# A change to a kernel

A Trainium2 kernel in raw Bass. Each change is traced through the code before it is run; then its result is given, and at the end why.

## The inputs

From the reference program:

~~~python
kernel_name = 'mk_adaln_ffn_d1_seqx_r8_fa1f01'
~~~

The reference program's inputs, by name, type and shape:

~~~text
x: float32 [128, 32, 512]
cond_128: float32 [128, 128]
L0_cond_W0: float32 [128, 128]
L0_cond_b0: float32 [128]
L0_cond_W1: float32 [128, 128]
L0_cond_b1: float32 [128]
L0_cond_W2: float32 [128, 8]
L0_cond_b2: float32 [8]
L0_cond_weight: float32 [8, 32, 32, 1]
L0_cond_bias_k: float32 [8, 32]
L0_ffn_W_base: float32 [512, 512]
L0_ffn_gate_W: float32 [8, 512]
L0_ffn_A: float32 [8, 8, 512]
L0_ffn_B: float32 [8, 512, 8]
~~~

## The kernel

This version passes the check below.

~~~python
import concourse.bass as bass
from concourse import mybir
from contextlib import ExitStack
def adaln_moe_ffn_kernel(nc, x, cond, w0, b0, w1, b1, w2, b2, mix_w, mix_b, w_base, gate_w, lora_a, lora_b, out):
    f32, f32r = mybir.dt.float32, mybir.dt.float32r
    ALU = mybir.AluOpType
    ACT = mybir.ActivationFunctionType
    AX = mybir.AxisListType
    P = 128
    BATCH, CH, D = x.shape
    K = mix_w.shape[0]
    E, R, _ = lora_a.shape
    ER = E * R
    GA = ER + E
    SPT = P // CH
    TILES = BATCH // SPT
    C = D // P
    SLOTS = 4
    GROUPS = TILES // SLOTS
    QUAD = 32
    PARTS = P // QUAD
    HALF = D // 2
    WIDE = D + GA
    LOW = -3.0e38
    OPB = P // CH
    BLOCKS = CH // OPB
    x_tiles = x.rearrange("(t s) c d -> t (s c) d", s=SPT)
    out_tiles = out.rearrange("(t s) c d -> t (s c) d", s=SPT)
    ctx = ExitStack()
    with ctx:
        def sb(name, shape, dt=f32):
            return ctx.enter_context(nc.sbuf_tensor(name, shape, dt))
        def sem(name):
            return ctx.enter_context(nc.semaphore(name))
        ident = sb("ident", [P, P])
        ones = sb("ones", [P, P])
        ones_r = sb("ones_r", [P, P], f32r)
        cond_sb = sb("cond_sb", [P, P])
        condT = sb("condT", [P, P])
        w0_sb = sb("w0_sb", [P, P])
        w1_sb = sb("w1_sb", [P, P])
        w2_sb = sb("w2_sb", [P, K])
        b0_col = sb("b0_col", [P, 1])
        b1_col = sb("b1_col", [P, 1])
        b2_row = sb("b2_row", [1, K])
        h1T = sb("h1T", [P, P])
        h2T = sb("h2T", [P, P])
        att_max = sb("att_max", [P, 1])
        att_neg = sb("att_neg", [P, 1])
        att_exp = sb("att_exp", [P, K])
        att_sum = sb("att_sum", [P, 1])
        att_inv = sb("att_inv", [P, 1])
        att = sb("att", [P, K])
        att_parts = sb("att_parts", [P, PARTS, QUAD])
        attT = sb("attT", [P, BATCH], f32r)
        mix_raw = sb("mix_raw", [P, CH + 1, CH])
        mix_parts = sb("mix_parts", [P, CH + 1, CH], f32r)
        agg_nat = sb("agg_nat", [P, CH + 1, CH])
        warm = sb("warm", [P, 1])
        agg_bd = sb("agg_bd", [P, TILES, SPT, CH])
        agg_b = sb("agg_b", [P, TILES])
        w_nat = sb("w_nat", [P, C, D])
        wT_hi = sb("wT_hi", [P, C, WIDE], f32r)
        wT_lo = sb("wT_lo", [P, C, WIDE], f32r)
        ga_nat = sb("ga_nat", [GA, D])
        b_nat = sb("b_nat", [P, C, ER])
        b_twice = sb("b_twice", [P, C, 2, ER])
        bT_hi = sb("bT_hi", [P, D], f32r)
        bT_lo = sb("bT_lo", [P, D], f32r)
        w_sum = sb("w_sum", [P, D])
        ga_sum = sb("ga_sum", [P, GA])
        x_sb = sb("x_sb", [P, SLOTS, D])
        xb = sb("xb", [P, SLOTS, D])
        xb_part = sb("xb_part", [P, 2, D])
        y_hi = sb("y_hi", [P, 2, C, P], f32r)
        y_lo = sb("y_lo", [P, 2, C, P], f32r)
        ga = sb("ga", [P, GA + 6])
        top8 = sb("top8", [P, 8])
        taken = sb("taken", [P, 8])
        rest = sb("rest", [P, E + 6])
        chosen = sb("chosen", [P, E])
        gap = sb("gap", [P, 2, E])
        gap_exp = sb("gap_exp", [P, 2, E])
        gate = sb("gate", [P, E])
        gate_total = sb("gate_total", [P, 1])
        gate_inv = sb("gate_inv", [P, 1])
        hs = sb("hs", [P, ER])
        hs_parts = sb("hs_parts", [P, 2, 2, ER])
        hsT = sb("hsT", [P, 2, P], f32r)
        o_sb = sb("o_sb", [P, SLOTS, D])
        ps = ctx.enter_context(nc.psum_tensor("ps", [P, 8, 512], f32))
        YT, HT, OA, OB = 0, 2, 4, 6
        ident_ready, ones_ready = sem("ident_ready"), sem("ones_ready")
        raw_zeroed, bd_zeroed, warm_ready = sem("raw_zeroed"), sem("bd_zeroed"), sem("warm_ready")
        fill_step = sem("fill_step")
        cond_in, w0_in, w1_in, w2_in = sem("cond_in"), sem("w0_in"), sem("w1_in"), sem("w2_in")
        mixb_in, b0_in, b1_in, b2_in = sem("mixb_in"), sem("b0_in"), sem("b1_in"), sem("b2_in")
        mix_in, ga_in, b_in = sem("mix_in"), sem("ga_in"), sem("b_in")
        w_in = [sem(f"w_in{a}") for a in range(C)]
        mix_hi_ready, mix_parted, mixb_ready = sem("mix_hi_ready"), sem("mix_parted"), sem("mixb_ready")
        condT_ps, condT_ready = sem("condT_ps"), sem("condT_ready")
        h_ps, h_ready = sem("h_ps"), sem("h_ready")
        logits_ps, att_step, att_exp_ready = sem("logits_ps"), sem("att_step"), sem("att_exp_ready")
        att_ready, attT_ps, attT_ready = sem("att_ready"), sem("attT_ps"), sem("attT_ready")
        wT_ps, w_hi_ready, w_lo_ready = sem("wT_ps"), sem("w_hi_ready"), sem("w_lo_ready")
        gaT_ps, ga_hi_ready, ga_lo_ready = sem("gaT_ps"), sem("ga_hi_ready"), sem("ga_lo_ready")
        b_copied, bT_ps, b_hi_ready, b_lo_ready = sem("b_copied"), sem("bT_ps"), sem("b_hi_ready"), sem("b_lo_ready")
        nat_ps, nat_by_act, nat_by_dve = sem("nat_ps"), sem("nat_by_act"), sem("nat_by_dve")
        aggT_ps, agg_by_act, agg_by_dve = sem("aggT_ps"), sem("agg_by_act"), sem("agg_by_dve")
        aggb_ps, aggb_ready = sem("aggb_ps"), sem("aggb_ready")
        wsum_ps, wsum_ready, gasum_ps, gasum_ready = sem("wsum_ps"), sem("wsum_ready"), sem("gasum_ps"), sem("gasum_ready")
        x_in = [sem(f"x_in{k}") for k in range(SLOTS)]
        stored = [sem(f"stored{k}") for k in range(SLOTS)]
        mixed = sem("mixed")
        yhi_ready, ylo_ready = sem("yhi_ready"), sem("ylo_ready")
        ga_done = sem("ga_done")
        gate_step = sem("gate_step")
        gap_ready, gap_exp_ready = sem("gap_ready"), sem("gap_exp_ready")
        hs_ready, hsT_ps, hsT_ready = sem("hs_ready"), sem("hsT_ps"), sem("hsT_ready")
        lora_done, half_ready, out_ready = sem("lora_done"), sem("half_ready"), sem("out_ready")
        xb_step, xb_ready = sem("xb_step"), sem("xb_ready")
        hs_step = sem("hs_step")
        LINKS = 8
        block = ctx.enter_context(nc.Block())
        @block.sync
        def _(sp):
            sp.dma_start(cond_sb[:], cond).then_inc(cond_in, 16)
            sp.dma_start(w0_sb[:], w0).then_inc(w0_in, 16)
            sp.dma_start(w1_sb[:], w1).then_inc(w1_in, 16)
            sp.dma_start(w2_sb[:], w2).then_inc(w2_in, 16)
            sp.wait_ge(raw_zeroed, 1)
            for q in range(PARTS):
                rows = slice(q * QUAD, q * QUAD + K)
                sp.dma_start(mix_raw[rows, 0:CH, :], mix_w.rearrange("k o i a -> k o (i a)")).then_inc(mix_in, 16)
            for a in range(C):
                sp.dma_start(w_nat[:, a], w_base[a * P:(a + 1) * P, :]).then_inc(w_in[a], 16)
            for q in range(PARTS):
                sp.dma_start(mix_raw[q * QUAD:q * QUAD + K, CH, :], mix_b).then_inc(mixb_in, 16)
            for a in range(C):
                sp.dma_start(b_nat[:, a].rearrange("p (e r) -> p e r", e=E),
                             lora_b.rearrange("e (a p) r -> a p e r", p=P)[a]).then_inc(b_in, 16)
            for k in range(SLOTS):
                sp.dma_start(x_sb[:, k], x_tiles[k]).then_inc(x_in[k], 16)
            def step(t, k, first, last, turn):
                if not first:
                    sp.wait_ge(out_ready, t)
                    sp.dma_start(out_tiles[t - 1], o_sb[:, (k - 1) % SLOTS]).then_inc(stored[(k - 1) % SLOTS], 16)
                if not turn:
                    sp.wait_ge(mixed, t + 1)
                    sp.wait_ge(xb_ready, t + 1)
                    sp.dma_start(x_sb[:, k], x_tiles[t + SLOTS]).then_inc(x_in[k], 16)
            for k in range(SLOTS):
                step(k, k, k == 0, False, False)
            with sp.Fori(1, GROUPS - 1) as g:
                for k in range(SLOTS):
                    step(g * SLOTS + k, k, False, False, False)
            for k in range(SLOTS):
                step((GROUPS - 1) * SLOTS + k, k, False, k == SLOTS - 1, True)
            sp.wait_ge(half_ready, TILES)
            sp.dma_start(out_tiles[TILES - 1][:, HALF:D], o_sb[:, SLOTS - 1, HALF:D]).then_inc(stored[SLOTS - 1], 16)
            sp.wait_ge(out_ready, TILES)
            sp.dma_start(out_tiles[TILES - 1][:, 0:HALF], o_sb[:, SLOTS - 1, 0:HALF]).then_inc(stored[SLOTS - 1], 16)
            for k in range(SLOTS - 1):
                sp.wait_ge(stored[k], 16 * GROUPS)
            sp.wait_ge(stored[SLOTS - 1], 16 * (GROUPS + 1))
        @block.gpsimd
        def _(pool):
            nc.gpsimd.memset(ident[:], 0.0).then_inc(fill_step, 1)
            pool.dma_start(b0_col[:], b0.rearrange("(p a) -> p a", a=1)).then_inc(b0_in, 16)
            pool.wait_ge(fill_step, 1)
            nc.gpsimd.affine_select(out=ident[:], in_=ident[:], compare_op=ALU.not_equal, fill=1.0, base=0,
                                    pattern=[[-1, P]], channel_multiplier=1).then_inc(ident_ready, 1)
            pool.dma_start(b1_col[:], b1.rearrange("(p a) -> p a", a=1)).then_inc(b1_in, 16)
            pool.dma_start(b2_row[:], b2.rearrange("(a k) -> a k", a=1)).then_inc(b2_in, 16)
            nc.gpsimd.memset(ones[:], 1.0).then_inc(ones_ready, 1)
            nc.gpsimd.memset(att_parts[:], 0.0).then_inc(ones_ready, 1)
            nc.gpsimd.memset(ones_r[:].bitcast(f32), 1.0).then_inc(ones_ready, 1)
            pool.dma_start(ga_nat[0:ER, :], lora_a.rearrange("e r d -> (e r) d")).then_inc(ga_in, 16)
            pool.dma_start(ga_nat[ER:GA, :], gate_w).then_inc(ga_in, 16)
            half = TILES // 2
            nc.gpsimd.memset(agg_bd[:, half:TILES], 0.0).then_inc(bd_zeroed, 1)
            pool.wait_ge(mixb_in, 16 * PARTS)
            nc.gpsimd.tensor_copy(mix_parts[:, CH], mix_raw[:, CH]).then_inc(fill_step, 1)
            pool.wait_ge(fill_step, 2)
            los = slice(P // 2, P)
            nc.gpsimd.tensor_tensor(mix_parts[los, CH], mix_raw[los, CH], mix_parts[los, CH].bitcast(f32),
                                    ALU.subtract).then_inc(mixb_ready, 1)
            pool.wait_ge(mixb_ready, 1)
            nc.gpsimd.memset(ga[:], LOW).then_inc(ones_ready, 1)
            nc.gpsimd.memset(taken[:], LOW).then_inc(ones_ready, 1)
            pool.wait_ge(b_in, 16 * C)
            nc.gpsimd.tensor_copy(b_twice[:, :, 0], b_nat[:]).then_inc(b_copied, 1)
            nc.gpsimd.tensor_copy(b_twice[:, :, 1], b_nat[:]).then_inc(b_copied, 1)
            pool.wait_ge(wsum_ready, 1)
            pool.wait_ge(aggb_ready, SPT)
            def step(t, k, turn, peeled):
                pool.wait_ge(x_in[k], 16 * turn + 16)
                nc.gpsimd.tensor_tensor(xb_part[:, k % 2], w_sum[:],
                                        agg_b[:, bass.ds(t, 1)].to_broadcast([P, D]), ALU.mult).then_inc(xb_step, 1)
                pool.wait_ge(xb_step, t + 1)
                if not peeled:
                    pool.wait_ge(out_ready, t - SLOTS + 1)
                nc.gpsimd.tensor_tensor(xb[:, k], xb_part[:, k % 2], x_sb[:, k], ALU.add).then_inc(xb_ready, 1)
            for k in range(SLOTS):
                step(k, k, 0, True)
            with pool.Fori(1, GROUPS) as g:
                for k in range(SLOTS):
                    step(g * SLOTS + k, k, g, False)
        def agg_pieces(o, bank):
            half = BLOCKS // 2
            for s in range(SPT):
                src = ps[o * CH:(o + 1) * CH, 6 + bank, :].rearrange("p (j t s) -> p s t j", s=SPT, t=TILES)[:, s]
                dst = agg_bd[s * CH:(s + 1) * CH, :, s, :] \
                    .rearrange("p t (j o) -> p o t j", o=OPB)[:, o, :, bank * half:(bank + 1) * half]
                yield dst, src
        @block.scalar
        def _(act):
            act.wait_ge(warm_ready, 1)
            nc.scalar.activation(warm[:], warm[:], ACT.Gelu)
            def w_hi(a):
                act.wait_ge(wT_ps, a + 1)
                nc.scalar.activation(wT_hi[:, :, a * P:(a + 1) * P], ps[:, 2 + a % 2, :].rearrange("p (c n) -> p c n", c=C),
                                     ACT.Copy).then_inc(w_hi_ready, 1)
            act.wait_ge(h_ps, 1)
            act.wait_ge(b0_in, 16)
            nc.scalar.activation(h1T[:], ps[:, 0, P:2 * P], ACT.Gelu, bias=b0_col[:]).then_inc(h_ready, 1)
            act.wait_ge(h_ps, 2)
            act.wait_ge(b1_in, 16)
            nc.scalar.activation(h2T[:], ps[:, 0, 2 * P:3 * P], ACT.Gelu, bias=b1_col[:]).then_inc(h_ready, 1)
            act.wait_ge(att_step, 2)
            nc.scalar.activation(att_exp[:], ps[:, 0, 3 * P:3 * P + K], ACT.Exp, bias=att_neg[:],
                                 accum_out=att_sum[:]).then_inc(att_exp_ready, 1)
            w_hi(0)
            w_hi(1)
            act.wait_ge(nat_ps, 1)
            nc.scalar.copy(agg_nat[:, 0:CH // 2].rearrange("p o i -> p (o i)"), ps[:, 4, :]).then_inc(nat_by_act, 1)
            act.wait_ge(nat_ps, 3)
            nc.scalar.copy(agg_nat[:, CH], ps[:, 0, P:P + CH]).then_inc(nat_by_act, 1)
            act.wait_ge(gaT_ps, 1)
            nc.scalar.activation(wT_hi[:, :, D:WIDE], ps[:, 1, 0:C * GA].rearrange("p (c n) -> p c n", c=C),
                                 ACT.Copy).then_inc(ga_hi_ready, 1)
            act.wait_ge(bd_zeroed, 2)
            for bank in range(2):
                act.wait_ge(aggT_ps, bank + 1)
                for o in (2, 3):
                    for dst, src in agg_pieces(o, bank):
                        nc.scalar.copy(dst, src).then_inc(agg_by_act, 1)
            w_hi(2)
            w_hi(3)
            act.wait_ge(aggb_ps, 1)
            for s in range(SPT):
                nc.scalar.copy(agg_b[s * CH:(s + 1) * CH, :], ps[0:CH, 4, 256:256 + BATCH]
                                      .rearrange("p (t s) -> p s t", s=SPT)[:, s]).then_inc(aggb_ready, 1)
            def yhi(t, k):
                act.wait_ge(mixed, t + 1)
                nc.scalar.activation(y_hi[:, k % 2], ps[:, YT + k % 2, :].rearrange("p (c n) -> p c n", c=C),
                                     ACT.Copy).then_inc(yhi_ready, 1)
            def copy_hsT(t, k):
                act.wait_ge(hsT_ps, t + 1)
                nc.scalar.activation(hsT[:, k % 2], ps[:, HT, 0:P], ACT.Copy, scale=2.0).then_inc(hsT_ready, 1)
            yhi(0, 0)
            yhi(1, 1)
            act.wait_ge(bT_ps, 1)
            nc.scalar.activation(bT_hi[:], ps[:, 5, :], ACT.Copy).then_inc(b_hi_ready, 1)
            act.wait_ge(gasum_ps, 1)
            nc.scalar.activation(ga_sum[:], ps[:, 2, P:P + GA], ACT.Copy).then_inc(gasum_ready, 1)
            act.wait_ge(wsum_ps, 1)
            nc.scalar.activation(w_sum[:], ps[:, 3, :], ACT.Copy).then_inc(wsum_ready, 1)
            def step(t, k, first, last):
                if not first:
                    copy_hsT(t - 1, (k - 1) % SLOTS)
                act.wait_ge(gap_ready, t + 1)
                nc.scalar.activation(gap_exp[:, k % 2], gap[:, k % 2], ACT.Exp).then_inc(gap_exp_ready, 1)
                if not last:
                    yhi(t + 2, k)
            for k in range(SLOTS):
                step(k, k, k == 0, False)
            with act.Fori(1, GROUPS - 1) as g:
                for k in range(SLOTS):
                    step(g * SLOTS + k, k, False, False)
            for k in range(SLOTS):
                step((GROUPS - 1) * SLOTS + k, k, False, k >= SLOTS - 2)
            copy_hsT(TILES - 1, SLOTS - 1)
        @block.vector
        def _(dve):
            nc.vector.memset(warm[:], 0.0).then_inc(warm_ready, 1)
            nc.vector.memset(mix_raw[:], 0.0).then_inc(raw_zeroed, 1)
            half = TILES // 2
            nc.vector.memset(agg_bd[:, 0:half // 2], 0.0)
            dve.wait_ge(condT_ps, 1)
            nc.vector.tensor_copy(condT[:], ps[:, 0, 0:P]).then_inc(condT_ready, 1)
            nc.vector.memset(agg_bd[:, half // 2:half], 0.0).then_inc(bd_zeroed, 1)
            def w_lo(a):
                dve.wait_ge(w_hi_ready, a + 1)
                cols = slice(a * P, (a + 1) * P)
                nc.vector.tensor_tensor(wT_lo[:, :, cols], ps[:, 2 + a % 2, :].rearrange("p (c n) -> p c n", c=C),
                                        wT_hi[:, :, cols].bitcast(f32), ALU.subtract).then_inc(w_lo_ready, 1)
            dve.wait_ge(mix_in, 16 * PARTS)
            nc.vector.tensor_copy(mix_parts[:, 0:CH], mix_raw[:, 0:CH]).then_inc(mix_hi_ready, 1)
            dve.wait_ge(mix_hi_ready, 1)
            los, half = slice(P // 2, P), CH // 2
            nc.vector.tensor_tensor(mix_parts[los, 0:half], mix_raw[los, 0:half], mix_parts[los, 0:half].bitcast(f32),
                                    ALU.subtract).then_inc(mix_parted, 1)
            dve.wait_ge(logits_ps, 1)
            nc.vector.reduce_max(att_max[:], ps[:, 0, 3 * P:3 * P + K], AX.X).then_inc(att_step, 1)
            dve.wait_ge(att_step, 1)
            nc.vector.tensor_scalar(att_neg[:], att_max[:], -1.0, None, ALU.mult).then_inc(att_step, 1)
            nc.vector.tensor_tensor(mix_parts[los, half:CH], mix_raw[los, half:CH], mix_parts[los, half:CH].bitcast(f32),
                                    ALU.subtract).then_inc(mix_parted, 1)
            dve.wait_ge(att_exp_ready, 1)
            nc.vector.reciprocal(att_inv[:], att_sum[:]).then_inc(att_step, 1)
            dve.wait_ge(att_step, 3)
            nc.vector.tensor_scalar(att[:], att_exp[:], att_inv[:], None, ALU.mult).then_inc(att_step, 1)
            dve.wait_ge(att_step, 4)
            dve.wait_ge(ones_ready, 2)
            pairs = att_parts[:].rearrange("p (a h) n -> p a h n", h=2)
            twice = att[:].rearrange("p (a n) -> p a n", a=1).to_broadcast([P, 2, K])
            nc.vector.tensor_copy(pairs[:, :, 0, 0:K].bitcast(f32r), twice).then_inc(att_step, 1)
            dve.wait_ge(att_step, 5)
            nc.vector.tensor_tensor(pairs[:, :, 1, 0:K], twice, pairs[:, :, 0, 0:K], ALU.subtract).then_inc(att_ready, 1)
            dve.wait_ge(attT_ps, 1)
            nc.vector.tensor_copy(attT[:], ps[:, 0, 0:BATCH]).then_inc(attT_ready, 1)
            w_lo(0)
            dve.wait_ge(nat_ps, 2)
            nc.vector.tensor_copy(agg_nat[:, CH // 2:CH].rearrange("p o i -> p (o i)"), ps[:, 5, :]).then_inc(nat_by_dve, 1)
            w_lo(1)
            dve.wait_ge(ga_hi_ready, 1)
            nc.vector.tensor_tensor(wT_lo[:, :, D:WIDE], ps[:, 1, 0:C * GA].rearrange("p (c n) -> p c n", c=C),
                                    wT_hi[:, :, D:WIDE].bitcast(f32), ALU.subtract).then_inc(ga_lo_ready, 1)
            dve.wait_ge(bd_zeroed, 2)
            for bank in range(2):
                dve.wait_ge(aggT_ps, bank + 1)
                for o in (0, 1):
                    for dst, src in agg_pieces(o, bank):
                        nc.vector.tensor_copy(dst, src).then_inc(agg_by_dve, 1)
            w_lo(2)
            w_lo(3)
            def ylo(t, k):
                dve.wait_ge(yhi_ready, t + 1)
                nc.vector.tensor_tensor(y_lo[:, k % 2], ps[:, YT + k % 2, :].rearrange("p (c n) -> p c n", c=C),
                                        y_hi[:, k % 2].bitcast(f32), ALU.subtract).then_inc(ylo_ready, 1)
            def link(ins, t, n):
                ins.then_inc(gate_step, 1)
                dve.wait_ge(gate_step, LINKS * t + n)
            def choose(t, k):
                bank, gp = OB + k % 2, k % 2
                scalar = agg_b[:, bass.ds(t, 1)]
                dve.wait_ge(ga_done, t + 1)
                link(nc.vector.scalar_tensor_tensor(
                    out=ga[:, ER:GA], in0=ga_sum[:, ER:GA], scalar=scalar,
                    in1=ps[:, bank, HALF + ER:HALF + GA], op0=ALU.mult, op1=ALU.add), t, 1)
                nc.vector.scalar_tensor_tensor(
                    out=ga[:, 0:ER], in0=ga_sum[:, 0:ER], scalar=scalar,
                    in1=ps[:, bank, HALF:HALF + ER], op0=ALU.mult, op1=ALU.add).then_inc(gate_step, 1)
                link(nc.vector.max(top8[:], ga[:, ER:GA]), t, 3)
                link(nc.vector.tensor_copy(taken[:, 0:2], top8[:, 0:2]), t, 4)
                nc.vector.tensor_scalar(gap[:, gp], ga[:, ER:GA], top8[:, 0:1], None, ALU.subtract).then_inc(gap_ready, 1)
                link(nc.vector.match_replace(rest[:], taken[:], ga[:, ER:GA + 6], LOW), t, 5)
                nc.vector.tensor_tensor(chosen[:], rest[:, 0:E], ga[:, ER:GA], ALU.not_equal).then_inc(gate_step, 1)
            def scale(t, k):
                gp = k % 2
                dve.wait_ge(gate_step, LINKS * t + 6)
                dve.wait_ge(gap_exp_ready, t + 1)
                link(nc.vector.scalar_tensor_tensor(out=gate[:], in0=gap_exp[:, gp], scalar=1.0, in1=chosen[:],
                                                    op0=ALU.mult, op1=ALU.mult, accum_out=gate_total[:]), t, 7)
                link(nc.vector.reciprocal(gate_inv[:], gate_total[:]), t, 8)
                nc.vector.scalar_tensor_tensor(
                    out=hs[:].rearrange("p (e r) -> p e r", e=E), in0=ga[:, 0:ER].rearrange("p (e r) -> p e r", e=E),
                    scalar=gate_inv[:], in1=gate[:].rearrange("p (e a) -> p e a", a=1).to_broadcast([P, E, R]),
                    op0=ALU.mult, op1=ALU.mult).then_inc(hs_step, 1)
                dve.wait_ge(hs_step, 2 * t + 1)
                nc.vector.tensor_copy(hs_parts[:, gp, 0].bitcast(f32r), hs[:]).then_inc(hs_step, 1)
                dve.wait_ge(hs_step, 2 * t + 2)
                nc.vector.tensor_tensor(hs_parts[:, gp, 1], hs[:], hs_parts[:, gp, 0], ALU.subtract).then_inc(hs_ready, 1)
            def finish(t, k, turn, peeled):
                dve.wait_ge(lora_done, 2 * t + 1)
                dve.wait_ge(xb_ready, t + 1)
                if not peeled:
                    dve.wait_ge(stored[k], 16 * turn)
                nc.vector.tensor_tensor(o_sb[:, k, HALF:D], ps[:, OB + k % 2, 0:HALF], xb[:, k, HALF:D],
                                        ALU.add).then_inc(half_ready, 1)
                dve.wait_ge(lora_done, 2 * t + 2)
                nc.vector.tensor_tensor(o_sb[:, k, 0:HALF], ps[:, OA + k % 2, 0:HALF], xb[:, k, 0:HALF],
                                        ALU.add).then_inc(out_ready, 1)
            ylo(0, 0)
            ylo(1, 1)
            dve.wait_ge(b_hi_ready, 1)
            nc.vector.tensor_tensor(bT_lo[:], ps[:, 5, :], bT_hi[:].bitcast(f32), ALU.subtract).then_inc(b_lo_ready, 1)
            dve.wait_ge(gasum_ready, 1)
            dve.wait_ge(aggb_ready, SPT)
            dve.wait_ge(ones_ready, 5)
            def step(t, k, turn, first, last, peeled):
                choose(t, k)
                if last and k == SLOTS - 1:
                    scale(t, k)
                if not first:
                    back = 1 if k == 0 else 0
                    finish(t - 1, (k - 1) % SLOTS, turn - back, peeled)
                if not (last and k == SLOTS - 1):
                    scale(t, k)
                if not last:
                    ylo(t + 2, k)
            for k in range(SLOTS):
                step(k, k, 0, k == 0, False, True)
            for k in range(SLOTS):
                step(SLOTS + k, k, 1, False, False, k == 0)
            with dve.Fori(2, GROUPS - 1) as g:
                for k in range(SLOTS):
                    step(g * SLOTS + k, k, g, False, False, False)
            for k in range(SLOTS):
                step((GROUPS - 1) * SLOTS + k, k, GROUPS - 1, False, k >= SLOTS - 2, False)
            finish(TILES - 1, SLOTS - 1, GROUPS - 1, False)
        @block.tensor
        def _(pe):
            def turn_w(a):
                pe.wait_ge(w_in[a], 16)
                if a >= 2:
                    pe.wait_ge(w_lo_ready, a - 1)
                for c in range(C):
                    last = nc.tensor.transpose(ps[:, 2 + a % 2, c * P:(c + 1) * P], w_nat[:, a, c * P:(c + 1) * P],
                                               ident[:])
                last.then_inc(wT_ps, 1)
            pe.wait_ge(ident_ready, 1)
            pe.wait_ge(cond_in, 16)
            nc.tensor.transpose(ps[:, 0, 0:P], cond_sb[:], ident[:]).then_inc(condT_ps, 1)
            pe.wait_ge(condT_ready, 1)
            pe.wait_ge(w0_in, 16)
            nc.tensor.matmul(ps[:, 0, P:2 * P], w0_sb[:], condT[:], start=True, stop=True).then_inc(h_ps, 1)
            pe.wait_ge(h_ready, 1)
            pe.wait_ge(w1_in, 16)
            nc.tensor.matmul(ps[:, 0, 2 * P:3 * P], w1_sb[:], h1T[:], start=True, stop=True).then_inc(h_ps, 1)
            pe.wait_ge(h_ready, 2)
            pe.wait_ge(w2_in, 16)
            pe.wait_ge(b2_in, 16)
            pe.wait_ge(ones_ready, 1)
            nc.tensor.matmul(ps[:, 0, 3 * P:3 * P + K], h2T[:], w2_sb[:], start=True, stop=False)
            nc.tensor.matmul(ps[:, 0, 3 * P:3 * P + K], ones[0:1, :], b2_row[:], start=False, stop=True).then_inc(logits_ps, 1)
            turn_w(0)
            turn_w(1)
            pe.wait_ge(att_ready, 1)
            nc.tensor.transpose(ps[:, 0, 0:BATCH], att_parts[:].rearrange("p a n -> p (a n)"), ident[:]).then_inc(attT_ps, 1)
            pe.wait_ge(attT_ready, 1)
            pe.wait_ge(mix_parted, 2)
            half = CH // 2
            nc.tensor.matmul(ps[:, 4, :], attT[:], mix_parts[:, 0:half].rearrange("p o i -> p (o i)"),
                             start=True, stop=True).then_inc(nat_ps, 1)
            nc.tensor.matmul(ps[:, 5, :], attT[:], mix_parts[:, half:CH].rearrange("p o i -> p (o i)"),
                             start=True, stop=True).then_inc(nat_ps, 1)
            pe.wait_ge(mixb_ready, 1)
            nc.tensor.matmul(ps[:, 0, P:P + CH], attT[:], mix_parts[:, CH], start=True, stop=True).then_inc(nat_ps, 1)
            pe.wait_ge(ga_in, 32)
            for c in range(C):
                last = nc.tensor.transpose(ps[:, 1, c * GA:(c + 1) * GA], ga_nat[:, c * P:(c + 1) * P],
                                           ident[0:GA, 0:GA])
            last.then_inc(gaT_ps, 1)
            for j in range(BLOCKS):
                if j == 0:
                    pe.wait_ge(nat_by_act, 1)
                if j == BLOCKS // 2:
                    pe.wait_ge(nat_by_dve, 1)
                last = nc.tensor.transpose(ps[:, 6 + j // 4, (j % 4) * P:(j % 4 + 1) * P],
                                           agg_nat[:, j * OPB:(j + 1) * OPB].rearrange("p o i -> p (o i)"), ident[:])
                if (j + 1) % (BLOCKS // 2) == 0:
                    last.then_inc(aggT_ps, 1)
            pe.wait_ge(nat_by_act, 2)
            nc.tensor.transpose(ps[0:CH, 4, 256:256 + BATCH], agg_nat[:, CH], ident[:]).then_inc(aggb_ps, 1)
            turn_w(2)
            turn_w(3)
            pe.wait_ge(b_copied, 2)
            for a in range(C):
                last = nc.tensor.transpose(ps[:, 5, a * P:(a + 1) * P], b_twice[:, a].rearrange("p h n -> p (h n)"), ident[:])
            last.then_inc(bT_ps, 1)
            def mix(t, k, turn):
                pe.wait_ge(x_in[k], 16 * turn + 16)
                rhs = agg_bd[:].rearrange("p t s o -> p t (s o)")[:, bass.ds(t, 1), :].rearrange("p t n -> p (t n)")
                for c in range(C):
                    last = nc.tensor.matmul(ps[:, YT + k % 2, c * P:(c + 1) * P], x_sb[:, k, c * P:(c + 1) * P],
                                            rhs, start=True, stop=True)
                last.then_inc(mixed, 1)
            def base(t, k, out, cols, terms=range(3)):
                for term in terms:
                    if term == 2:
                        pe.wait_ge(ylo_ready, t + 1)
                    y, w = (y_lo if term == 2 else y_hi), (wT_lo if term == 1 else wT_hi)
                    for c in range(C):
                        last = nc.tensor.matmul(out, y[:, k % 2, c], w[:, c, cols], start=(term == 0 and c == 0),
                                                stop=(term == 2 and c == C - 1))
                return last
            def lora(t, k):
                pe.wait_ge(hsT_ready, t + 1)
                for bank, cols in ((OB, slice(HALF, D)), (OA, slice(0, HALF))):
                    out = ps[:, bank + k % 2, 0:HALF]
                    nc.tensor.matmul(out, hsT[:, k % 2], bT_hi[:, cols], start=False, stop=False, skip_group_check=True)
                    nc.tensor.matmul(out, hsT[:, k % 2], bT_lo[:, cols], start=False, stop=True,
                                     skip_group_check=True).then_inc(lora_done, 1)
            def turn_hs(t, k):
                pe.wait_ge(hs_ready, t + 1)
                nc.tensor.transpose(ps[:, HT, 0:P], hs_parts[:, k % 2].rearrange("p h n -> p (h n)"),
                                    ident[:]).then_inc(hsT_ps, 1)
            def sum_rows(out, cols):
                for c in range(C):
                    nc.tensor.matmul(out, ones_r[:], wT_hi[:, c, cols], start=(c == 0), stop=False)
                    last = nc.tensor.matmul(out, ones_r[:], wT_lo[:, c, cols], start=False, stop=(c == C - 1))
                return last
            def step(t, k, turn, first, last, peeled):
                if first:
                    pe.wait_ge(w_lo_ready, C)
                pe.wait_ge(yhi_ready, t + 1)
                if not peeled:
                    pe.wait_ge(half_ready, t - 1)
                base(t, k, ps[:, OB + k % 2, 0:HALF + GA], slice(HALF, WIDE)).then_inc(ga_done, 1)
                if first:
                    sum_rows(ps[:, 2, P:P + GA], slice(D, WIDE)).then_inc(gasum_ps, 1)
                    sum_rows(ps[:, 3, :], slice(0, D)).then_inc(wsum_ps, 1)
                    pe.wait_ge(aggb_ready, SPT)
                else:
                    turn_hs(t - 1, (k - 1) % SLOTS)
                if peeled and not first:
                    pe.wait_ge(b_lo_ready, 1)
                if not peeled:
                    pe.wait_ge(out_ready, t - 1)
                out, cols = ps[:, OA + k % 2, 0:HALF], slice(0, HALF)
                split = 1 if last else 2
                base(t, k, out, cols, range(split))
                if not first:
                    lora(t - 1, (k - 1) % SLOTS)
                base(t, k, out, cols, range(split, 3))
                if not last:
                    mix(t + 2, (k + 2) % SLOTS, turn + (1 if k >= SLOTS - 2 else 0))
            pe.wait_ge(agg_by_act, 4 * SPT)
            pe.wait_ge(agg_by_dve, 4 * SPT)
            mix(0, 0, 0)
            pe.wait_ge(ga_lo_ready, 1)
            mix(1, 1, 0)
            pe.wait_ge(ones_ready, 3)
            for k in range(SLOTS):
                step(k, k, 0, k == 0, False, k < 2)
            with pe.Fori(1, GROUPS - 1) as g:
                for k in range(SLOTS):
                    step(g * SLOTS + k, k, g, False, False, False)
            for k in range(SLOTS):
                step((GROUPS - 1) * SLOTS + k, k, GROUPS - 1, False, k >= SLOTS - 2, False)
            turn_hs(TILES - 1, SLOTS - 1)
            lora(TILES - 1, SLOTS - 1)
_INS = ["x", "cond_128", "L0_cond_W0", "L0_cond_b0", "L0_cond_W1", "L0_cond_b1", "L0_cond_W2", "L0_cond_b2",
        "L0_cond_weight", "L0_cond_bias_k", "L0_ffn_W_base", "L0_ffn_gate_W", "L0_ffn_A", "L0_ffn_B"]
def kernel(**inputs):
    import numpy as _np
    import concourse.bacc as _bacc
    from concourse import mybir as _mybir
    from concourse.bass_utils import run_bass_kernel_spmd as _run
    nc = _bacc.Bacc("TRN2", target_bir_lowering=False, num_devices=1)
    arrays, args = {}, []
    for name in _INS:
        a = _np.ascontiguousarray(inputs[name])
        arrays[f"in_{name}_dram"] = a
        args.append(nc.dram_tensor(f"in_{name}_dram", a.shape, _mybir.dt.from_np(a.dtype), kind="ExternalInput").ap())
    args.append(nc.dram_tensor("out_dram", inputs["x"].shape, _mybir.dt.float32, kind="ExternalOutput").ap())
    adaln_moe_ffn_kernel(nc, *args)
    r = _run(nc, [arrays], core_ids=[0])
    return r.results[0]["out_dram"]
~~~

## The check

Each version is built for the chip and then run in the instruction-level simulator with its race detector on. The run must end, and the outputs must be finite and agree with the reference within bounds. A version can fail by a data race, a semaphore race, a deadlock, NaN or inf, wrong values, a read of memory that it has not written, or a refusal by the build. The simulator fills memory that was never written with NaN and refuses most reads of bytes that still belong to an earlier tile.

## Change 1, to the kernel above

~~~diff
--- before.py
+++ after.py
@@ -24,6 +24,7 @@
     LOW = -3.0e38
     OPB = P // CH
     BLOCKS = CH // OPB
+    FIRST, OTHERS = slice(0, 2), slice(2, TILES)
     x_tiles = x.rearrange("(t s) c d -> t (s c) d", s=SPT)
     out_tiles = out.rearrange("(t s) c d -> t (s c) d", s=SPT)
     ctx = ExitStack()
@@ -206,12 +207,11 @@
             with pool.Fori(1, GROUPS) as g:
                 for k in range(SLOTS):
                     step(g * SLOTS + k, k, g, False)
-        def agg_pieces(o, bank):
-            half = BLOCKS // 2
+        def agg_pieces(o, tiles):
             for s in range(SPT):
-                src = ps[o * CH:(o + 1) * CH, 6 + bank, :].rearrange("p (j t s) -> p s t j", s=SPT, t=TILES)[:, s]
-                dst = agg_bd[s * CH:(s + 1) * CH, :, s, :] \
-                    .rearrange("p t (j o) -> p o t j", o=OPB)[:, o, :, bank * half:(bank + 1) * half]
+                src = ps[o * CH:(o + 1) * CH, 4:6, :].rearrange("p a n -> p (a n)") \
+                    .rearrange("p (j t s) -> p s t j", s=SPT, t=TILES)[:, s, tiles]
+                dst = agg_bd[s * CH:(s + 1) * CH, :, s, :].rearrange("p t (j o) -> p o t j", o=OPB)[:, o, tiles]
                 yield dst, src
         @block.scalar
         def _(act):
@@ -240,17 +240,14 @@
             nc.scalar.activation(wT_hi[:, :, D:WIDE], ps[:, 1, 0:C * GA].rearrange("p (c n) -> p c n", c=C),
                                  ACT.Copy).then_inc(ga_hi_ready, 1)
             act.wait_ge(bd_zeroed, 2)
-            for bank in range(2):
-                act.wait_ge(aggT_ps, bank + 1)
+            act.wait_ge(aggT_ps, 1)
+            def spread(tiles):
                 for o in (2, 3):
-                    for dst, src in agg_pieces(o, bank):
+                    for dst, src in agg_pieces(o, tiles):
                         nc.scalar.copy(dst, src).then_inc(agg_by_act, 1)
+            spread(FIRST)
             w_hi(2)
             w_hi(3)
-            act.wait_ge(aggb_ps, 1)
-            for s in range(SPT):
-                nc.scalar.copy(agg_b[s * CH:(s + 1) * CH, :], ps[0:CH, 4, 256:256 + BATCH]
-                                      .rearrange("p (t s) -> p s t", s=SPT)[:, s]).then_inc(aggb_ready, 1)
             def yhi(t, k):
                 act.wait_ge(mixed, t + 1)
                 nc.scalar.activation(y_hi[:, k % 2], ps[:, YT + k % 2, :].rearrange("p (c n) -> p c n", c=C),
@@ -259,9 +256,14 @@
                 act.wait_ge(hsT_ps, t + 1)
                 nc.scalar.activation(hsT[:, k % 2], ps[:, HT, 0:P], ACT.Copy, scale=2.0).then_inc(hsT_ready, 1)
             yhi(0, 0)
+            act.wait_ge(aggb_ps, 1)
+            for s in range(SPT):
+                nc.scalar.copy(agg_b[s * CH:(s + 1) * CH, :], ps[0:CH, 7, 0:BATCH]
+                                      .rearrange("p (t s) -> p s t", s=SPT)[:, s]).then_inc(aggb_ready, 1)
+            spread(OTHERS)
             yhi(1, 1)
             act.wait_ge(bT_ps, 1)
-            nc.scalar.activation(bT_hi[:], ps[:, 5, :], ACT.Copy).then_inc(b_hi_ready, 1)
+            nc.scalar.activation(bT_hi[:], ps[:, 7, :], ACT.Copy).then_inc(b_hi_ready, 1)
             act.wait_ge(gasum_ps, 1)
             nc.scalar.activation(ga_sum[:], ps[:, 2, P:P + GA], ACT.Copy).then_inc(gasum_ready, 1)
             act.wait_ge(wsum_ps, 1)
@@ -328,11 +330,12 @@
             nc.vector.tensor_tensor(wT_lo[:, :, D:WIDE], ps[:, 1, 0:C * GA].rearrange("p (c n) -> p c n", c=C),
                                     wT_hi[:, :, D:WIDE].bitcast(f32), ALU.subtract).then_inc(ga_lo_ready, 1)
             dve.wait_ge(bd_zeroed, 2)
-            for bank in range(2):
-                dve.wait_ge(aggT_ps, bank + 1)
+            dve.wait_ge(aggT_ps, 1)
+            def spread(tiles):
                 for o in (0, 1):
-                    for dst, src in agg_pieces(o, bank):
+                    for dst, src in agg_pieces(o, tiles):
                         nc.vector.tensor_copy(dst, src).then_inc(agg_by_dve, 1)
+            spread(FIRST)
             w_lo(2)
             w_lo(3)
             def ylo(t, k):
@@ -383,9 +386,10 @@
                 nc.vector.tensor_tensor(o_sb[:, k, 0:HALF], ps[:, OA + k % 2, 0:HALF], xb[:, k, 0:HALF],
                                         ALU.add).then_inc(out_ready, 1)
             ylo(0, 0)
+            spread(OTHERS)
             ylo(1, 1)
             dve.wait_ge(b_hi_ready, 1)
-            nc.vector.tensor_tensor(bT_lo[:], ps[:, 5, :], bT_hi[:].bitcast(f32), ALU.subtract).then_inc(b_lo_ready, 1)
+            nc.vector.tensor_tensor(bT_lo[:], ps[:, 7, :], bT_hi[:].bitcast(f32), ALU.subtract).then_inc(b_lo_ready, 1)
             dve.wait_ge(gasum_ready, 1)
             dve.wait_ge(aggb_ready, SPT)
             dve.wait_ge(ones_ready, 5)
@@ -458,18 +462,13 @@
                     pe.wait_ge(nat_by_act, 1)
                 if j == BLOCKS // 2:
                     pe.wait_ge(nat_by_dve, 1)
-                last = nc.tensor.transpose(ps[:, 6 + j // 4, (j % 4) * P:(j % 4 + 1) * P],
+                last = nc.tensor.transpose(ps[:, 4 + j // 4, (j % 4) * P:(j % 4 + 1) * P],
                                            agg_nat[:, j * OPB:(j + 1) * OPB].rearrange("p o i -> p (o i)"), ident[:])
-                if (j + 1) % (BLOCKS // 2) == 0:
-                    last.then_inc(aggT_ps, 1)
+            last.then_inc(aggT_ps, 1)
             pe.wait_ge(nat_by_act, 2)
-            nc.tensor.transpose(ps[0:CH, 4, 256:256 + BATCH], agg_nat[:, CH], ident[:]).then_inc(aggb_ps, 1)
+            nc.tensor.transpose(ps[0:CH, 7, 0:BATCH], agg_nat[:, CH], ident[:]).then_inc(aggb_ps, 1)
             turn_w(2)
             turn_w(3)
-            pe.wait_ge(b_copied, 2)
-            for a in range(C):
-                last = nc.tensor.transpose(ps[:, 5, a * P:(a + 1) * P], b_twice[:, a].rearrange("p h n -> p (h n)"), ident[:])
-            last.then_inc(bT_ps, 1)
             def mix(t, k, turn):
                 pe.wait_ge(x_in[k], 16 * turn + 16)
                 rhs = agg_bd[:].rearrange("p t s o -> p t (s o)")[:, bass.ds(t, 1), :].rearrange("p t n -> p (t n)")
@@ -497,6 +496,13 @@
                 pe.wait_ge(hs_ready, t + 1)
                 nc.tensor.transpose(ps[:, HT, 0:P], hs_parts[:, k % 2].rearrange("p h n -> p (h n)"),
                                     ident[:]).then_inc(hsT_ps, 1)
+            def turn_b():
+                pe.wait_ge(b_copied, 2)
+                pe.wait_ge(aggb_ready, SPT)
+                for a in range(C):
+                    last = nc.tensor.transpose(ps[:, 7, a * P:(a + 1) * P],
+                                               b_twice[:, a].rearrange("p h n -> p (h n)"), ident[:])
+                last.then_inc(bT_ps, 1)
             def sum_rows(out, cols):
                 for c in range(C):
                     nc.tensor.matmul(out, ones_r[:], wT_hi[:, c, cols], start=(c == 0), stop=False)
@@ -506,17 +512,19 @@
                 if first:
                     pe.wait_ge(w_lo_ready, C)
                 pe.wait_ge(yhi_ready, t + 1)
+                if peeled and not first:
+                    pe.wait_ge(b_lo_ready, 1)
                 if not peeled:
                     pe.wait_ge(half_ready, t - 1)
                 base(t, k, ps[:, OB + k % 2, 0:HALF + GA], slice(HALF, WIDE)).then_inc(ga_done, 1)
                 if first:
+                    turn_b()
                     sum_rows(ps[:, 2, P:P + GA], slice(D, WIDE)).then_inc(gasum_ps, 1)
                     sum_rows(ps[:, 3, :], slice(0, D)).then_inc(wsum_ps, 1)
-                    pe.wait_ge(aggb_ready, SPT)
+                    pe.wait_ge(agg_by_act, 4 * SPT)
+                    pe.wait_ge(agg_by_dve, 4 * SPT)
                 else:
                     turn_hs(t - 1, (k - 1) % SLOTS)
-                if peeled and not first:
-                    pe.wait_ge(b_lo_ready, 1)
                 if not peeled:
                     pe.wait_ge(out_ready, t - 1)
                 out, cols = ps[:, OA + k % 2, 0:HALF], slice(0, HALF)
@@ -527,8 +535,8 @@
                 base(t, k, out, cols, range(split, 3))
                 if not last:
                     mix(t + 2, (k + 2) % SLOTS, turn + (1 if k >= SLOTS - 2 else 0))
-            pe.wait_ge(agg_by_act, 4 * SPT)
-            pe.wait_ge(agg_by_dve, 4 * SPT)
+            pe.wait_ge(agg_by_act, 2 * SPT)
+            pe.wait_ge(agg_by_dve, 2 * SPT)
             mix(0, 0, 0)
             pe.wait_ge(ga_lo_ready, 1)
             mix(1, 1, 0)
~~~

### Trace

**Step 1. Hunks in order.**
- New names `FIRST = slice(0, 2)`, `OTHERS = slice(2, TILES)`.
- `agg_pieces(o, tiles)` reads `ps[..., 4:6, :]` as one 1024-column row and writes a tile range of `agg_bd` over all `j`.
- ACT: one wait `aggT_ps >= 1`, `spread(FIRST)`, and the `agg_b` copies move behind `yhi(0, 0)` and read bank 7. `spread(OTHERS)` stands before `yhi(1, 1)`; `bT_hi` reads bank 7.
- DVE: same split; `spread(OTHERS)` after `ylo(0, 0)`; `bT_lo` reads bank 7.
- PE: block transposes go to banks 4 and 5 with one increment. The bias transpose goes to bank 7. The b transposes become `turn_b` (bank 7, waiting `b_copied` and `aggb_ready`).
- PE `step`: the `b_lo_ready` wait moves ahead of the OB base; `turn_b()` is added; `aggb_ready` is replaced by `agg_by_act`/`agg_by_dve >= 4 * SPT`. Before `mix(0, 0, 0)` the counts drop to `2 * SPT`.

**Step 2. Sizes.** `ps[:, 4, :]` takes `half * CH` = 512 columns with `half = CH // 2`, so CH = 32. Then SPT = 4, TILES = 32 with BATCH = 128, OPB = 4, BLOCKS = 8, GROUPS = 8. `ps[:, 3, :]` holds D, so D = 512 and C = 4. `b_twice` transposes to 128 rows, so ER = 64.

**Step 3. Addressing of the new pieces.** Block j is written at bank 4 + j//4, column (j%4)·128 + batch. Flattened over 4:6 that is j·128 + 4t + s, matching `(j t s)` with 8·32·4 = 1024. The source for FIRST is [32, 2, 8] with steps 4 and 128. The destination is [32, 2, 8] with steps 128 (t) and 4 (j), channel 4j + o. Shapes match. OTHERS gives [32, 30, 8] on both sides. j = 0..7 covers all 32 channels, and tiles 0..1 plus 2..31 cover everything once.

**Step 4. Is a read across two banks legal?** The source crosses from bank 4 to bank 5 between j = 3 and j = 4 within the same partitions. The Trainium skill's advanced details page states that trn2 allows reading multiple PSUM banks with a single instruction. Operands are fp32 PSUM into fp32 SBUF on ACT and DVE, both of which reach PSUM. There are at most three dims. Legal.

**Step 5. Do ACT and DVE collide in banks 4 and 5?** ACT takes o = 2, 3, partitions 64–127. DVE takes o = 0, 1, partitions 0–63. The skill's PSUM page puts the collision at bank × 32-partition quadrant, and these quadrants are disjoint for both spreads.

**Step 6. Block transposes overwriting banks 4 and 5.** These banks hold the `attT` products. j = 0 waits `nat_by_act >= 1`, attached to the ACT copy of bank 4. j = 4 waits `nat_by_dve >= 1`, attached to the DVE copy of bank 5. While j = 0..3 write bank 4, DVE may read bank 5, a different bank. `aggT_ps` is incremented by j = 7; matmuls complete in program order per the skill's TensorE page, so one increment covers all eight.

**Step 7. Counts.** `spread(FIRST)`: 2 values of o × 4 values of s = 8 increments on each engine = `2 * SPT`. After OTHERS: 16 = `4 * SPT`. Each semaphore has one incrementing engine with a strict FIFO, so value 8 can only mean that FIRST is finished. No foreign increment can satisfy it.

**Step 8. `mix(0)` and `mix(1)` against OTHERS.** `mix(t)` reads `agg_bd` columns 128t..128t+127, thus 0–255. OTHERS starts at 256. With Python-int t the slice is fixed. Zeros in tiles 0 and 1 come from DVE's first memset, ahead on DVE of the memset carrying `bd_zeroed`; both spreaders wait `bd_zeroed >= 2`, and PE follows both. `mix(2)` stands at the end of step 0, after PE waits 16 on both semaphores. Loop trips t = 6 upward are later still. Disjoint, then ordered.

**Step 9. Bank 4/5 reuse by OA.** Step 0 writes bank 4 with `base(..., OA)`. The wait in front is `agg_by_act >= 16` and `agg_by_dve >= 16`, so every spread read is complete. Step 1 writes bank 5, later on PE. The old `agg_b` reader of bank 4 is gone.

**Step 10. Bank 7.** Chain: the bias transpose writes columns 0–127 of partitions 0–31. ACT waits `aggb_ps`, copies four times and raises `aggb_ready` to 4. `turn_b` waits for 4 before overwriting. ACT reads `bT_hi` after `bT_ps`; DVE reads after `b_hi_ready`. Who else writes bank 7? `base(1, 1, ps[:, OB + 1, ...])`. The moved `if peeled and not first: pe.wait_ge(b_lo_ready, 1)` now stands before it, and `b_lo_ready` is on the last reader. Had it stayed lower, this would have been a collision; its new position orders it. Step 0 uses bank 6, which has no earlier user now.

**Step 11. Accumulation bits.** `turn_b` runs between step 0's OB group (bank 6) and its OA group (bank 4), in bank 7 only. A transpose clears bits only in its own bank. `lora(0)` with `start=False` adds into banks 6 and 4, whose bits remain set from `base(0)`. `base(1)` begins bank 7 with `start=True`, after the transposes. Sums hold.

**Step 12. Removed waits.** The old `aggb_ready` wait in step 0 guarded bank 4; it is now inside `turn_b`. Readers of `agg_b` keep their own: Pool `aggb_ready >= SPT` and DVE `aggb_ready >= SPT`. On PE, `bT_hi`/`bT_lo` are first read by `lora(0)` in step 1, after `b_lo_ready`. The b copy keeps `b_copied >= 2`.

**Step 13. Does anything cycle?** PE: `mix(0)` needs 8+8, given before any dependence on `mixed`. ACT `w_hi(2)`, `w_hi(3)` need `turn_w`, which PE issues before the mixes. ACT `yhi(0)` needs mixed 1, then `aggb_ps` (already issued), OTHERS, then `yhi(1)` needing mixed 2. PE reaches `mix(1)` through `ga_lo_ready`, which DVE gave earlier. Step 0 needs `w_lo_ready` 4 and `ylo_ready` 1, both before OTHERS on DVE. `turn_b` needs `aggb_ready`, given without further PE work, and `b_copied`, given by Pool before it waits on `wsum_ready`. ACT then takes `bT_ps`, `gasum_ps`, `wsum_ps` in the order PE issues them. Step 1's `b_lo_ready` needs `ylo(1)` and `bT_hi`, neither needing step 1. No cycle.

**Step 14. Remaining banks.** `mix(0)` overwrites bank 0 after `nat_by_act >= 2`, its last reader. `mix(1)` overwrites bank 1 after `ga_lo_ready`. `mix(2)` overwrites bank 0 after `ylo_ready >= 1`, inside term 2 of step 0. `sum_rows` in banks 2 and 3 follows `w_lo_ready >= 4`; `turn_hs(0)` in bank 2 needs `hs_ready`, which follows `gasum_ready`. The last trips t = 28..31 have no altered line in effect.

**Step 15. Weighing.** No fault was found. The riskiest new access is `mix(1)` reading `agg_bd` while OTHERS is being written, closed by `slice(2, TILES)` together with the `2 * SPT` waits. Next is bank 7, closed by the moved `b_lo_ready` wait. A remaining doubt is a builder or detector limit on the two-bank source. The forecast is a pass.

Verdict before the run: it passes the check (chance of passing: 89 in 100).

### Result

The version passed the check.

## Why change 1 passed

A near version deadlocked:

~~~text
DeadlockException: Deadlock detected!
simulate(): machine quiescent with 56 timeline(s) still parked — deadlock:
  core 0 I-1293: parked on SemWait { wait: SyncWait { sync_type: semaphore, id: 173, ant_name: Some("hsT_ready"), wait_mode: sem_ge_imm, wait_value: Some(1), wait_reg: None }, receive_overhead_ns: 29 }
  core 0 I-255: parked on SemWait { wait: SyncWait { sync_type: semaphore, id: 176, ant_name: Some("out_ready"), wait_mode: sem_ge_reg, wait_value: None, wait_reg: Some("Pool_tmp_252") }, receive_overhead_ns: 35 }
[cut]
~~~

From that version to this one:

~~~diff
--- before.py
+++ after.py
@@ -497,4 +497,11 @@
                 nc.tensor.transpose(ps[:, HT, 0:P], hs_parts[:, k % 2].rearrange("p h n -> p (h n)"),
                                     ident[:]).then_inc(hsT_ps, 1)
+            def turn_b():
+                pe.wait_ge(b_copied, 2)
+                pe.wait_ge(aggb_ready, SPT)
+                for a in range(C):
+                    last = nc.tensor.transpose(ps[:, 7, a * P:(a + 1) * P],
+                                               b_twice[:, a].rearrange("p h n -> p (h n)"), ident[:])
+                last.then_inc(bT_ps, 1)
             def sum_rows(out, cols):
                 for c in range(C):
@@ -512,10 +519,5 @@
                 base(t, k, ps[:, OB + k % 2, 0:HALF + GA], slice(HALF, WIDE)).then_inc(ga_done, 1)
                 if first:
-                    pe.wait_ge(b_copied, 2)
-                    pe.wait_ge(aggb_ready, SPT)
-                    for a in range(C):
-                        last = nc.tensor.transpose(ps[:, 7, a * P:(a + 1) * P],
-                                                   b_twice[:, a].rearrange("p h n -> p (h n)"), ident[:])
-                    last.then_inc(bT_ps, 1)
+                    turn_b()
                     sum_rows(ps[:, 2, P:P + GA], slice(D, WIDE)).then_inc(gasum_ps, 1)
                     sum_rows(ps[:, 3, :], slice(0, D)).then_inc(wsum_ps, 1)
~~~

The easiest place to break is the added work inside PE `step`, because `last` is a parameter there. It decides `split = 1 if last else 2` and `if not last: mix(t + 2, ...)`. Here `turn_b()` is its own function, so its `last = nc.tensor.transpose(...)` is local and `step(0, ...)` still sees False and issues `mix(2)`.

The near version ran that loop inline in `step`. Its assignment replaced False with an instruction object, evidently truthy, so `mix(2)` was never emitted. ACT's step 0 ends in `yhi(2, 0)`, waiting for `mixed >= 3`, while only the two increments of `mix(0)` and `mix(1)` have been made. ACT therefore never reaches `copy_hsT(0, 0)`. PE in step 1 stops in `lora(0, 0)` at `hsT_ready >= 1`, which matches the printed wait of I-1293, and the next `mix` stands behind it. Pool's parked `out_ready` wait (I-255) follows: likely t = 4, waiting for 1. ACT's own wait is not in the shown part of the message. The deciding rule is Python scoping, from the code.

The memory side also holds. OTHERS starts at tile 2 while `mix(0)` and `mix(1)` read tiles 0 and 1. Bank 7 passes to `base(1, ...)` only after `b_lo_ready`.

The trace in hindsight. The forecast was right. Steps 8, 10 and 13 carried it: tile ranges 0..1 against 2..31, the moved `b_lo_ready` wait, and the startup order of the engines. Step 8 states that `mix(2)` stands at the end of step 0, which is true, but never tests the `if not last` guard against the new assignments to `last`; step 13 stops before the chain `mix(2)`, `yhi(2, 0)`, `copy_hsT(0, 0)`, `lora(0, 0)`. That is the risk the near version met. The pass settles step 15's doubt about the two-bank source for the builder and simulator; a chip run is not run.

To carry over. When instructions are added inside a Python builder function, check every name they assign against its parameters and later conditions: a reused name such as `last` can silently drop an instruction that another engine waits for.
